# A change to a kernel

A Trainium2 kernel in raw Bass. Each change is traced through the code before it is run; then its result is given, and at the end why.

## The inputs

From the reference program:

~~~python
kernel_name = 'mk_prb_d1_jaxref_r4_a417ac'
_drawn_inputs = setup_inputs
def setup_inputs(seed: int=0):
    np.random.seed(seed)
    _w = jnp.asarray
    def _L0_attn_setup():
        import jax, jax.numpy as jnp
        import numpy as np
        D_MODEL = 256
        N_HEAD = 16
        HEAD_DIM = D_MODEL // N_HEAD
        key = jax.random.key(seed)
        k1, k2, k3 = jax.random.split(key, 3)
        x = jax.random.normal(k1, (2, 512, D_MODEL), dtype=jnp.float32)
        w_in = jax.random.normal(k2, (3 * D_MODEL, D_MODEL), dtype=jnp.float32) * (1.0 / np.sqrt(D_MODEL))
        w_out = jax.random.normal(k3, (D_MODEL, D_MODEL), dtype=jnp.float32) * (1.0 / np.sqrt(D_MODEL))
        return {'x': x, 'w_in': w_in, 'w_out': w_out}
    _L0_attn_in = _L0_attn_setup()
    def _L0_ffn_setup():
        import jax, jax.numpy as jnp
        import numpy as np
        DIM = 256
        def _reference_tuple_inner(x, W_r, W_k, W_v, mu_r, mu_k):
            B, T, C = x.shape
            x_prev = jnp.concatenate([jnp.zeros((B, 1, C), x.dtype), x[:, :-1, :]], axis=1)
            xr = mu_r * x + (1.0 - mu_r) * x_prev
            xk = mu_k * x + (1.0 - mu_k) * x_prev
            r = jax.nn.sigmoid(jnp.einsum('btc,dc->btd', xr, W_r))
            k = jnp.einsum('btc,dc->btd', xk, W_k)
            k_act = jnp.square(jax.nn.relu(k))
            out = r * jnp.einsum('btc,dc->btd', k_act, W_v)
            new_state = x[:, -1, :]
            return (out, new_state)
        key = jax.random.key(seed)
        ks = jax.random.split(key, 6)
        B, T, C = (8, 512, DIM)
        x = jax.random.normal(ks[0], (B, T, C), dtype=jnp.float32)
        s = 1.0 / np.sqrt(C)
        W_r = jax.random.uniform(ks[1], (C, C), jnp.float32, -s, s)
        W_k = jax.random.uniform(ks[2], (C, C), jnp.float32, -s, s)
        W_v = jax.random.uniform(ks[3], (C, C), jnp.float32, -s, s)
        mu_r = jax.random.uniform(ks[4], (C,), jnp.float32)
        mu_k = jax.random.uniform(ks[5], (C,), jnp.float32)
        return {'x': x, 'W_r': W_r, 'W_k': W_k, 'W_v': W_v, 'mu_r': mu_r, 'mu_k': mu_k}
    _L0_ffn_in = _L0_ffn_setup()
    _d = {'L0_attn_x': _L0_attn_in['x'], 'L0_attn_w_in': _L0_attn_in['w_in'], 'L0_attn_w_out': _L0_attn_in['w_out'], 'L0_ffn_W_r': _L0_ffn_in['W_r'], 'L0_ffn_W_k': _L0_ffn_in['W_k'], 'L0_ffn_W_v': _L0_ffn_in['W_v'], 'L0_ffn_mu_r': _L0_ffn_in['mu_r'], 'L0_ffn_mu_k': _L0_ffn_in['mu_k']}
    _x0 = _d['L0_attn_x']
    _d['L0_attn_x'] = jax.random.normal(jax.random.fold_in(jax.random.key(seed), 1), (2, 2048, 256), dtype=_x0.dtype)
    del _x0
    return _d
def setup_inputs(seed=0):
    import zlib
    import numpy as np
    out = dict(_drawn_inputs(seed))
    spreads = {}
    factors = {'L0_ffn_W_r': 3.308, 'L0_ffn_mu_r': 6.652}
    for name, (base, spread) in spreads.items():
        noise = np.random.default_rng([zlib.crc32(name.encode()), seed]).standard_normal(out[name].shape)
        drawn = base * np.exp(spread * noise) if base else spread * noise
        out[name] = jnp.asarray(drawn.astype(out[name].dtype))
    for name, factor in factors.items():
        out[name] = (out[name] * factor).astype(out[name].dtype)
    return out
~~~

## The kernel

This version passes the check below. Parts that the changes do not touch are left out, as marked.

~~~python
from contextlib import ExitStack
import concourse.bass as bass
from concourse import mybir
F32 = mybir.dt.float32
BF16 = mybir.dt.bfloat16
F32R = mybir.dt.float32r
ALU = mybir.AluOpType
ACT = mybir.ActivationFunctionType
AX_X = mybir.AxisListType.X
P = 128
B, T, C = 2, 2048, 256
H, HD = 16, 16
# ... lines 13 to 15 left out
CH = 512
NCH = T // CH
SUB = CH // P
NT = T // P
GH = 4
NG = H // GH
HW = 32
NEG = -1e30
LOWEST = -3e38
Q_PARTS = (0, 1, 0)
K_PARTS = (0, 0, 1)
ROWS = HD * len(Q_PARTS)
SHIFT_PARTS = 2
KROWS = ROWS + SHIFT_PARTS
HALF = 64
# ... lines 31 to 46 stand in the diff
KT0 = [SUB * u * (u + 1) // 2 for u in range(NCH + 1)]
KTILES = KT0[NCH]
SLOTS = KTILES * GH
OUT_AT = {**{(2, 8 + k): k for k in range(4)}, **{(3, k): 4 + k for k in range(16)}}
OUTS = B * NT
DIAGS = 8
# ... lines 53 to 55 left out
SRING = 3
MRING = 2
MBANKS = 2 * MRING
def piece(f):
    u = max(v for v in range(NCH) if PIECE0[v] <= f)
    js, pc = divmod(f - PIECE0[u], u + 1)
    j, s = divmod(js, SUB)
    return u, j, s, pc, (CH if pc < u else P * (s + 1))
def key_tiles(u):
    return SUB * (u + 1)
def first_query(u, kt):
# ... lines 67 to 79 stand in the diff
    return SPREAD[u, kt, half], KT0[u] + kt >= AHEAD_FROM
def score_uses(first, last):
    uses = []
    for u in range(NCH):
        for kt in range(key_tiles(u)):
            uses += [("scores", (KT0[u] + kt) * GH + at) for at in range(GH // 2)]
            if first and (u, kt) in FIRST_SV_AT:
# ... lines 87 to 94 stand in the diff
    return (score_uses(first, last).index((what, which)) + 2 * first) % SRING
def rows_of(h, rows):
    return slice(h // 2 * HALF, h // 2 * HALF + rows)
def pieces_beside_tokens(n, step):
    def until(at):
        return HEAD_START * min(max(0, at - PIECES_FROM), PIECES_UNTIL - PIECES_FROM) // (PIECES_UNTIL - PIECES_FROM)
    return range(until(n * TOKEN_STEPS + step), until(n * TOKEN_STEPS + step + 1))
def build(nc, x, w_in_t, w_r_t, w_k_t, w_v_t, w_out_t, mu_rk, out):
    parts_d = nc.dram_tensor("parts_d", [2, 2 * B, C, T], F32, kind="Internal").ap()
    vpad_d = nc.dram_tensor("vpad_d", [B * NG, P, NT, GH * HW], F32, kind="Internal").ap()
    ffn_d = nc.dram_tensor("ffn_d", [B * T, C], F32, kind="Internal").ap()
    with ExitStack() as whole:
        ident = whole.enter_context(nc.sbuf_tensor("ident", [P, P], F32))
        w_out_sb = whole.enter_context(nc.sbuf_tensor("w_out_sb", [P, CC, C], F32))
        consts_ready = whole.enter_context(nc.semaphore("consts_ready"))
        ops = Operands(nc, whole, parts_d, vpad_d)
        stores = Stores(nc, whole)
        block = whole.enter_context(nc.Block())
        stage_tokens(nc, block, x, w_in_t, w_r_t, w_k_t, w_v_t, w_out_t, mu_rk,
                     parts_d, vpad_d, ffn_d, ident, w_out_sb, consts_ready, ops, stores)
        with ExitStack() as ctx:
            attn_t = ctx.enter_context(nc.sbuf_tensor("attn_t", [P, B * CC, T], F32))
            stage_attention(nc, block, ops, stores, ident, attn_t, ffn_d, w_out_sb, out)
class Stores:
# ... lines 119 to 121 left out
    def __init__(self, nc, ctx):
        def sem(name):
            return ctx.enter_context(nc.semaphore(name))
# ... lines 125 to 137 left out
class Operands:
    def __init__(self, nc, ctx, parts_d, vpad_d):
        def sb(name, shape, dt=F32):
            return ctx.enter_context(nc.sbuf_tensor(name, shape, dt))
        def sem(name):
            return ctx.enter_context(nc.semaphore(name))
        self.LOADS = len(Q_PARTS) * 2 * 16
        self.q_op = sb("q_op", [P, 2, GH // 2, T], F32R)
        self.k_op = sb("k_op", [P, 2, GH // 2, T], F32R)
        self.v_sb = sb("v_sb", [P, 2, NT, GH * HW])
        self.after = sb("after", [P, NT, GH, HD])
        self.v_after = sb("v_after", [P, 2, NT, GH * HW])
        self.keys_after = sb("keys_after", [P, P])
        self.ones = sb("ones", [P, P])
        self.mask16 = sb("mask16", [P, 2, P], BF16)
        self.pick16 = sb("pick16", [P, 2, P], BF16)
# ... lines 154 to 160 stand in the diff
        self.v_loaded = [sem("v_loaded0"), sem("v_loaded1")]
        self.piece_ready, self.piece_reduced = sem("piece_ready"), sem("piece_reduced")
        self.max_ready = sem("max_ready")
        self.hi_ready, self.shift_ready = sem("shift_hi_ready"), sem("shift_ready")
# ... lines 165 to 173 stand in the diff
        pool.memset(self.ones[:], 1.0).then_inc(self.consts_set, 1)
        pool.memset(self.mask16[:], 0.0).then_inc(self.consts_set, 1)
        pool.memset(self.pick16[:], 0.0).then_inc(self.consts_set, 1)
# ... lines 177 to 179 left out
        pool.affine_select(out=self.keys_after[:], in_=self.ones[:], compare_op=ALU.is_gt, fill=0.0, base=0,
                           pattern=[[-1, P]], channel_multiplier=1).then_inc(self.consts_made, 1)
        for e in range(2):
            rows = slice(e * HALF, (e + 1) * HALF)
            for half in range(2):
                pool.wait_ge(self.consts_made, 1 + 4 * e + 2 * half)
                mask, pick = self.mask16[rows, half], self.pick16[rows, half]
                pool.affine_select(out=mask, in_=mask, compare_op=ALU.is_ge, fill=NEG, base=half * HALF,
                                   pattern=[[-1, P]], channel_multiplier=1).then_inc(self.consts_made, 1)
                pool.wait_ge(self.consts_made, 2 + 4 * e + 2 * half)
                pool.affine_select(out=pick, in_=pick, compare_op=ALU.not_equal, fill=1.0, base=half * HALF,
# ... lines 191 to 195 left out
        for half in range(2):
            counts = self.v_after[:, half].rearrange("p t (h w) -> p t h w", w=HW)[:, :, :, HD:HW]
            pool.iota(counts, pattern=[[-P, NT], [0, GH], [0, HW - HD]], base=T - 1, channel_multiplier=-1,
                      allow_small_or_imprecise_dtypes=True).then_inc(self.consts_made, 1)
    def place_ones(self, sp):
        sp.wait_ge(self.consts_set, 5)
        for e in range(2):
            rows = self.k_op[e * HALF + ROWS:e * HALF + KROWS].rearrange("r p j (n w) -> r (p j n) w", w=P).bitcast(F32)
            sp.dma_start(rows, self.ones[0:SHIFT_PARTS].unsqueeze(1).broadcast_to([SHIFT_PARTS, GH * NT, P])).then_inc(self.ones_placed, 16)
    def load_scores(self, sp, i, p):
        for r in range(len(Q_PARTS)):
            for e in range(2):
                rows = slice(e * HALF + r * HD, e * HALF + (r + 1) * HD)
                sp.dma_start(self.q_op[rows, p].bitcast(F32),
                             self.parts_in[Q_PARTS[r], 0, i, p, e]).then_inc(self.q_loaded[p], 16)
                sp.dma_start(self.k_op[rows, p].bitcast(F32),
                             self.parts_in[K_PARTS[r], 1, i, p, e]).then_inc(self.k_loaded[p], 16)
    def load_chunk(self, sp, c):
        cols = slice(c * CH, (c + 1) * CH)
        for r in range(len(Q_PARTS)):
            for e in range(2):
                rows = slice(e * HALF + r * HD, e * HALF + (r + 1) * HD)
                sp.dma_start(self.q_op[rows, 0, :, cols].bitcast(F32),
                             self.parts_in[Q_PARTS[r], 0, 0, 0, e][:, :, cols]).then_inc(self.chunk_loaded[c], 16)
                sp.dma_start(self.k_op[rows, 0, :, cols].bitcast(F32),
                             self.parts_in[K_PARTS[r], 1, 0, 0, e][:, :, cols]).then_inc(self.chunk_loaded[c], 16)
    def loaded(self, p, groups):
# ... lines 223 to 233 stand in the diff
        pool.wait_ge(self.v_loaded[p], 16 * loads)
        values = self.v_sb[:, p].rearrange("p t (h w) -> p t h w", w=HW)
        for j in range(NT - 2, -1, -1):
# ... lines 237 to 239 left out
    def score_piece(self, pe, ps_m, ring, f, p, base):
        u, j, s, pc, width = piece(f)
        pe.wait_ge(self.piece_reduced, base + f + 1 + MRING - ring)
        q0 = u * CH + s * P
        for e in (1, 0):
            rows = slice(e * HALF, e * HALF + ROWS)
            last = pe.matmul(ps_m[:, f % ring * 2 + e, 0:width], self.q_op[rows, p, j, q0:q0 + P],
                             self.k_op[rows, p, j, pc * CH:pc * CH + width], start=True, stop=(pc < u))
        if pc == u:
            for k in range(2):
                for e in (1, 0):
                    half = slice(e * HALF, (e + 1) * HALF)
                    last = pe.matmul(ps_m[:, f % ring * 2 + e, s * P + k * HALF:width], self.pick16[half, k],
                                     self.mask16[half, k, k * HALF:P], start=False, stop=(k == 1))
        last.then_inc(self.piece_ready, 1)
    def reduce_piece(self, dve, ps_m, ring, f, base):
        u, j, s, pc, width = piece(f)
        dve.wait_ge(self.piece_ready, base + f + 1)
        bank = f % ring * 2
        both = self.part_max[:, u].rearrange("p (e j s) c -> p e j s c", j=GH // 2, s=SUB)[:, :, j, s, pc]
        dve.tensor_reduce(both, ps_m[:, bank:bank + 2, 0:width], AX_X, ALU.max).then_inc(self.piece_reduced, 1)
    def max_step(self, dve, k, u, n, reduced):
        by_head = [self.shift[:, u, :, part].rearrange("p s h -> p h s") for part in range(SHIFT_PARTS)]
        if k == 0:
            dve.wait_ge(self.piece_reduced, reduced + MRING)
            dve.tensor_reduce(self.row_max[:, u].rearrange("p h s -> p (h s)"), self.part_max[:, u, :, 0:u + 2], AX_X,
                              ALU.max).then_inc(self.max_ready, 1)
        if k == 1:
            dve.wait_ge(self.max_ready, n + 1)
            dve.tensor_scalar(by_head[0].bitcast(F32R), self.row_max[:, u], -1.0, None, ALU.mult).then_inc(self.hi_ready, 1)
        if k == 2:
# ... lines 271 to 276 stand in the diff
            if k == 0 and close:
                for step in range(MAX_STEPS):
                    self.max_step(dve, step, u, n0 + u, base + PIECE0[u + 1])
            elif 0 <= k < MAX_STEPS and not (u == NCH - 1 or close):
                self.max_step(dve, k, u, n0 + u, base + PIECE0[u + 1])
def stage_tokens(nc, block, x, w_in_t, w_r_t, w_k_t, w_v_t, w_out_t, mu_rk,
                 parts_d, vpad_d, ffn_d, ident, w_out_sb, consts_ready, ops, stores):
    with ExitStack() as ctx:
        def sb(name, shape, dt=F32):
            return ctx.enter_context(nc.sbuf_tensor(name, shape, dt))
        def ps(name, shape):
            return ctx.enter_context(nc.psum_tensor(name, shape, F32))
        def sem(name):
            return ctx.enter_context(nc.semaphore(name))
# ... lines 291 to 306 left out
        xn_t = sb("xn_t", [P, CC, CH + 1])
        mixed = sb("mixed", [P, 2, CC, CH])
        parts = sb("parts", [P, 2, 2, 2 * CC, CH])
        v_pad = sb("v_pad", [P, 2, SUB, H, HW])
        k_act = sb("k_act", [P, CC, CH])
# ... lines 312 to 315 left out
        ps_m = ps("ps_pieces", [P, 2, CH])
# ... lines 317 to 335 left out
        def _(sp):
# ... lines 337 to 339 left out
            def batch(b, last):
                for c in range(NCH):
# ... lines 342 to 364 left out
                    for part in range(2):
                        dst = parts_d[part].rearrange("(z b) (cc p) t -> b p z cc t", b=B, p=P)
                        for z in range(2):
                            sp.dma_start(dst[b, :, z, :, c * CH:(c + 1) * CH],
                                         parts[:, par, part, z * CC:(z + 1) * CC]).then_inc(parts_stored[par], 16)
# ... lines 370 to 385 left out
            sp.sem_inc(ops.piece_reduced, MRING)
            for half in range(2):
                sp.sem_inc(ops.shift_loaded[half], ops.SHIFTS)
# ... lines 389 to 391 left out
        def _(pool):
# ... lines 393 to 405 left out
            pool.memset(ident[:], 0.0).then_inc(setup_done, 1)
# ... lines 407 to 410 left out
            pool.memset(v_pad[:, :, :, :, HD:HW], 1.0).then_inc(setup_done, 1)
# ... lines 412 to 440 left out
        def _(dve):
# ... lines 442 to 502 left out
        def _(act):
# ... lines 504 to 506 left out
            def keep_tokens(n, first):
                act.wait_ge(xt_ready, n + 1)
                act.copy(xn_t[:, :, 0:1], zeros[:] if first else xn_t[:, :, CH:CH + 1]).then_inc(halo_ready, 1)
                act.wait_ge(halo_ready, n + 1)
                act.copy(xn_t[:, :, 1:CH + 1], ps_xt[:]).then_inc(xn_t_ready, 1)
            def high_part(n, par, j):
                act.wait_ge(qk_ready, n * 4 + j + 1)
                act.activation(parts[:, par, 0, j].bitcast(F32R), ps_qk[:, j % 2], ACT.Copy,
                               scale=SCALE if j < CC else 1.0).then_inc(hi_ready, 1)
            def keep_v(n, par, half):
# ... lines 517 to 525 stand in the diff
                    n = b * NCH + c
                    stores = b * 2 + c // 2
# ... lines 528 to 535 stand in the diff
                    high_part(n, par, 2)
                    high_part(n, par, 3)
                    if not (last and c == NCH - 1):
# ... lines 539 to 546 stand in the diff
                        act.activation(ffn[:, par, half * 2:half * 2 + 2], ps_vr[:, half], ACT.Sigmoid).then_inc(gate_ready, 1)
                    if not (last and c == NCH - 1):
                        keep_tokens(n + 1, c == NCH - 1)
# ... lines 550 to 555 left out
        def _(pe):
            def turn_tokens(n):
# ... lines 558 to 560 left out
                for cc in range(CC):
                    for s in range(SUB):
                        last = pe.transpose(ps_xt[:, cc, s * P:(s + 1) * P], xn[:, s, cc * P:(cc + 1) * P], ident[:])
                last.then_inc(xt_ready, 1)
            def project_qk(n, j):
# ... lines 566 to 569 left out
                for cc in range(CC):
                    last = pe.matmul(ps_qk[:, j % 2], w_in_sb[:, cc, j * P:(j + 1) * P],
                                     xn_t[:, cc, 1:CH + 1], start=(cc == 0), stop=(cc == CC - 1))
                last.then_inc(qk_ready, 1)
            def two_tiles(psum, half, lhs, weights):
                for s in range(2):
                    for cc in range(CC):
                        t = half * 2 + s
# ... lines 578 to 591 stand in the diff
                    some = pieces_beside_tokens(*at)
                    for f in some:
                        if f == 0:
# ... lines 595 to 605 stand in the diff
                    for j in range(2):
                        project_qk(n, j)
                        pieces(c, j)
                    for half in range(2):
                        pe.wait_ge(gate_ready, n * 2 + half + 1)
                        two_tiles(ps_vr[:, half], half, xn_t[:, :, 1:CH + 1], w_in_sb[:, :, 2 * C:3 * C]).then_inc(v_ready, 1)
# ... lines 612 to 642 left out
def stage_attention(nc, block, ops, stores, ident, attn_t, ffn_d, w_out_sb, out):
    with ExitStack() as ctx:
        def sb(name, shape, dt=F32):
            return ctx.enter_context(nc.sbuf_tensor(name, shape, dt))
        def ps(name, shape):
            return ctx.enter_context(nc.psum_tensor(name, shape, F32))
        def sem(name):
            return ctx.enter_context(nc.semaphore(name))
        probs = sb("probs", [P, PRING, CH])
        masked_weight = sb("masked_weight", [P, NCH, GH * SUB])
        diag_weight = sb("diag_weight", [P, 2, GH * SUB, P])
        sums = sb("sums", [P, 2, CH])
        turned = sb("turned", [P, CH])
        inv_denom = sb("inv_denom", [P, CH // HW])
        normed = sb("normed", [P, 2, CH])
        ps_s = ps("ps_s", [P, SRING, CH])
        ps_m = ps("ps_m", [P, MBANKS, CH])
        ps_o = ps("ps_o", [P, CH])
        weight_ready, diag_ready = sem("weight_ready"), sem("diag_ready")
        suffix_ready, v_after_ready = sem("suffix_ready"), sem("v_after_ready")
        scores_ready, probs_ready, probs_masked, probs_used = (
            sem("scores_ready"), sem("probs_ready"), sem("probs_masked"), sem("probs_used"))
# ... lines 665 to 670 left out
        y_ready, total_ready = sem("y_ready"), sem("total_ready")
        ffn_tiles = ffn_d.rearrange("(n s p) c -> n p s c", s=SUB, p=P)
        out_tiles = out.rearrange("(n s p) c -> n p s c", s=SUB, p=P)
        passed = sem("passed_mask")
# ... lines 675 to 682 stand in the diff
                 for buf in (v_sb, v_after) for half in range(ORING // 2)]
        def unit_of(i, p, u):
            return (i * 2 + p) * NCH + u
# ... lines 686 to 688 left out
        def _(sp):
            def keep_normed(i, p, u):
                sp.wait_ge(normed_ready, unit_of(i, p, u) + 3)
                for h in range(GH):
                    row = (p * GH + h) * HD
                    sp.dma_start(attn_t[row:row + HD, i, u * CH:(u + 1) * CH],
                                 normed[h * HW:h * HW + HD, u % 2]).then_inc(normed_stored[u % 2], 16)
# ... lines 696 to 698 left out
            def group(i, p, first=False, last=False):
# ... lines 700 to 705 left out
                ops.place_shift(sp, p, 2, unit_of(i, p, 2))
                if not last:
                    sp.wait_ge(masked_done, unit_of(i, p, 0) + 1)
                    sp.wait_ge(probs_used, weighed_to(unit_of(i, p, 0)))
# ... lines 710 to 712 left out
                ops.place_shift(sp, p, 3, unit_of(i, p, 3))
# ... lines 714 to 716 left out
                if not last:
                    ops.place_shift(sp, 1 - p, 0, unit_of(i, p, NCH))
# ... lines 719 to 726 left out
            sp.sem_inc(probs_ready, SRING)
# ... lines 728 to 738 left out
            for s in normed_stored:
                sp.wait_ge(s, STORES * (1 + B * NG * NCH // 2))
# ... lines 741 to 743 left out
        def _(pool):
            def spread_weight(u, n):
# ... lines 746 to 748 left out
                for d in range(DIAGS):
                    some = slice(d * GH * SUB // DIAGS, (d + 1) * GH * SUB // DIAGS)
# ... lines 751 to 757 left out
            def group(i, p, first=False, last=False):
                G = i * 2 + p
                for u in range(NCH):
                    if u == 2 and not last:
                        pool.wait_ge(v_after_ready, G * 4 + 4)
                        ops.add_up_after(pool, 1 - p, G + 1, i + 1 + p)
                    if last and u == 1:
                        pool.wait_ge(masked_done, unit_of(i, p, 0) + 1)
                        pool.wait_ge(probs_used, weighed_to(unit_of(i, p, 0)))
# ... lines 767 to 771 left out
                    if u == NCH - 1 and not last:
                        spread_weight(0, unit_of(i, p, NCH))
                    for kt in range(SUB * u, SUB * u + SUB):
                        for h in range(GH):
                            slot = (KT0[u] + kt) * GH + h
                            pool.wait_ge(probs_ready, G * SLOTS + slot + 1 + SRING)
                            pool.sem_inc(passed, 1)
                            blk = probs[:, slot % PRING, 0:P]
# ... lines 780 to 783 left out
                    if u < NCH - 1:
                        spread_weight(u + 1, unit_of(i, p, u + 1))
# ... lines 786 to 794 left out
        def _(act):
            def weight(n, u):
                act.wait_ge(max_ready, n + 1)
                act.activation(masked_weight[:, u], row_max[:, u].rearrange("p h s -> p (h s)"), ACT.Exp,
                               scale=-1.0).then_inc(weight_ready, 1)
            def keep_suffix(p, quad, n, bank):
# ... lines 801 to 810 stand in the diff
                act.wait_ge(normed_ready, n + 1)
                act.copy(sums[:, par], ps_o[:]).then_inc(sums_ready, 1)
            def group(i, p, first=False, last=False):
                G = i * 2 + p
                for u in range(NCH):
                    nxt = NCH if u == NCH - 1 else 0
                    for kt in range(key_tiles(u)):
                        width = CH - first_query(u, kt)
                        act.wait_ge(probs_used, G * KTILES + KT0[u] + kt + 1)
                        for h in range(GH):
                            slot = (KT0[u] + kt) * GH + h
                            act.wait_ge(scores_ready, G * SLOTS + slot + 1)
                            act.activation(probs[:, slot % PRING, 0:width],
                                           ps_s[:, bank_of("scores", slot, first, last), 0:width], ACT.Exp).then_inc(probs_ready, 1)
                            if h != GH // 2 - 1:
                                continue
                            if first and (u, kt) in FIRST_SV_AT:
                                keep_suffix(0, FIRST_SV_AT[u, kt], FIRST_SV_AT[u, kt],
                                            bank_of("own suffix", FIRST_SV_AT[u, kt], first, last))
# ... lines 830 to 840 stand in the diff
                    keep_sums(unit_of(i, p, NCH - 1), 1)
            stores.parts_and_values(act)
            for u in range(2):
                weight(u, u)
# ... lines 845 to 850 left out
        def _(dve):
            def norm_step(k, n, par, stored):
                blocks = turned[:].rearrange("p (b w) -> p b w", w=HW)
                if k == 0:
                    if n == 0:
                        stores.ffn(dve)
                    dve.wait_ge(normed_ready, n + 2)
                    dve.wait_ge(sums_ready, n + 2)
                    dve.transpose(turned[:], sums[:, par]).then_inc(turned_ready, 1)
                if k == 1:
                    dve.wait_ge(turned_ready, n + 1)
                    dve.reciprocal(inv_denom[:], blocks[:, :, HD]).then_inc(denom_ready, 1)
                if k == 2:
                    dve.wait_ge(denom_ready, n + 1)
                    dve.tensor_tensor(blocks[:, :, 0:HD], blocks[:, :, 0:HD],
                                      inv_denom[:].unsqueeze(2).broadcast_to([P, CH // HW, HD]), ALU.mult).then_inc(divided, 1)
                if k == 3:
                    dve.wait_ge(divided, n + 1)
                    dve.wait_ge(normed_stored[par], (stored + 1) * STORES)
                    dve.transpose(normed[:, par], turned[:]).then_inc(normed_ready, 1)
            def add_tile(k):
                n, t = divmod(k, SUB)
                dve.wait_ge(ffn_loaded[n % ORING], 16 * (n // ORING + 1))
                dve.wait_ge(y_ready, k + 1)
                dve.tensor_tensor(total[n % ORING][:, t], total[n % ORING][:, t], ps_m[:, k % MBANKS, 0:C],
                                  ALU.add).then_inc(total_ready, 1)
            def group(i, p, first=False, last=False):
                G = i * 2 + p
                for u in range(NCH):
                    for hs in range(key_tiles(u) * GH):
                        some, ahead = pieces_at(u, hs // GH, hs % GH // 2)
                        if hs % 2 == 0 and not (ahead and last):
                            base = (G + ahead) * PIECES
# ... lines 884 to 893 stand in the diff
                    for k in range(NORM_STEPS):
                        norm_step(k, unit_of(i, p, NCH - 1), 1, G * (NCH // 2) + (NCH - 1) // 2)
                    for k in range(len(OUT_AT), OUTS):
# ... lines 897 to 903 left out
        def _(pe):
            def wait_for_bank(what, which, i, p, first, last):
                uses = score_uses(first, last)
                G = i * 2 + p
                at = uses.index((what, which)) - SRING
                if at < 0:
                    if not first:
                        pe.wait_ge(probs_ready, G * SLOTS + at + 1 + SRING)
                elif uses[at][0] == "scores":
# ... lines 913 to 928 stand in the diff
                values = v_sb[:, p, tiles].rearrange("p s (h w) -> p (s h) w", w=HW)[:, :, 0:HD]
                width = SUB * GH * HD
                pe.matmul(ps_s[:, bank, 0:width], keys_after[:], values, start=True, stop=False)
                pe.matmul(ps_s[:, bank, 0:width], ones[:], after[:, tiles].rearrange("p s h d -> p (s h d)"),
                          start=False, stop=True).then_inc(suffix_ready, 1)
            def score_tile(u, kt, at, i, p, first, last):
                slot = (KT0[u] + kt) * GH + at
                h = HEAD_AT[at]
                rows = rows_of(h, KROWS)
                q0 = first_query(u, kt)
                wait_for_bank("scores", slot, i, p, first, last)
                pe.matmul(ps_s[:, bank_of("scores", slot, first, last), 0:CH - q0], k_op[rows, p, h % 2, kt * P:(kt + 1) * P],
                          q_op[rows, p, h % 2, u * CH + q0:(u + 1) * CH], start=True, stop=True).then_inc(scores_ready, 1)
            def weigh_values(p, u, kt, G):
                n = G * NCH + u
                if kt == 0:
                    pe.wait_ge(sums_ready, n + 1)
                if kt < SUB * u:
                    pe.wait_ge(probs_ready, G * SLOTS + (KT0[u] + kt + 1) * GH + SRING)
                else:
                    pe.wait_ge(probs_masked, n * (SUB * GH) + (kt - SUB * u + 1) * GH)
                q0 = first_query(u, kt)
                for at, h in enumerate(HEAD_AT):
                    last = pe.matmul(ps_o[h * HW:(h + 1) * HW, q0:CH], v_sb[:, p, kt, h * HW:(h + 1) * HW],
                                     probs[:, ((KT0[u] + kt) * GH + at) % PRING, 0:CH - q0],
                                     start=(kt == 0), stop=(kt == key_tiles(u) - 1))
                last.then_inc(probs_used, 1)
            def masked_keys(p, u, G):
                pe.wait_ge(diag_ready, (G * NCH + u + 1) * DIAGS)
                pe.wait_ge(v_after_ready, G * 4 + 4)
                for s in range(SUB):
                    for h in range(GH):
                        last = pe.matmul(ps_o[h * HW:(h + 1) * HW, s * P:(s + 1) * P],
                                         v_after[:, p, u * SUB + s, h * HW:(h + 1) * HW],
                                         diag_weight[:, u % 2, h * SUB + s], start=False, stop=False)
                last.then_inc(masked_done, 1)
            def finish_unit(p, u, G, step):
                weigh_values(p, u, key_tiles(u) - LAG + step, G)
            def output_tile(k):
                n, t = divmod(k, SUB)
                b, c = divmod(n, NCH)
                if k < MBANKS:
                    pe.wait_ge(ops.piece_reduced, B * NG * PIECES + MRING)
                else:
                    pe.wait_ge(total_ready, k + 1 - MBANKS)
                pe.wait_ge(normed_stored[c % 2], ((b + 1) * NG * (NCH // 2) - (NCH // 2 - 1 - c // 2) + 1) * STORES)
                for cc in range(CC):
                    last = pe.matmul(ps_m[:, k % MBANKS, 0:C], attn_t[:, b * CC + cc, c * CH + t * P:c * CH + (t + 1) * P],
                                     w_out_sb[:, cc], start=(cc == 0), stop=(cc == CC - 1))
                last.then_inc(y_ready, 1)
            def between_scores(i, p, u, kt, first, last):
                G = i * 2 + p
                nxt = NCH if u == NCH - 1 else 0
                if kt == LAG - 1 and u > 0:
                    masked_keys(p, u - 1, G)
                elif kt == LAG - 1 and not first:
                    masked_keys(1 - p, NCH - 1, G - 1)
                if last and (u, kt) in OUT_AT:
                    output_tile(OUT_AT[u, kt])
                if first and (u, kt) in FIRST_SV_AT:
                    wait_for_bank("own suffix", FIRST_SV_AT[u, kt], i, p, first, last)
                    sum_suffix(0, FIRST_SV_AT[u, kt], 0, bank_of("own suffix", FIRST_SV_AT[u, kt], first, last))
# ... lines 991 to 1000 stand in the diff
                    pe.wait_ge(q_loaded[p], ops.loaded(p, i + 1))
                    pe.wait_ge(k_loaded[p], ops.loaded(p, i + 1))
                for u in range(NCH):
                    nxt = NCH if u == NCH - 1 else 0
                    pe.wait_ge(shift_loaded[u % 2], (G * (NCH // 2) + u // 2 + 2) * SHIFTS)
                    for kt in range(key_tiles(u)):
                        for at in range(GH):
                            score_tile(u, kt, at, i, p, first, last)
                            some, ahead = pieces_at(u, kt, at // 2)
                            if at % 2 == 0 and not (ahead and last):
                                for f in some:
# ... lines 1012 to 1014 left out
                                    ops.score_piece(pe, ps_m, MRING, f, 1 - p if ahead else p, (G + ahead) * PIECES)
                            if at == GH // 2 - 1:
                                between_scores(i, p, u, kt, first, last)
                            if at == GH - 1:
                                if kt >= LAG:
                                    weigh_values(p, u, kt - LAG, G)
                                elif u > 0:
                                    finish_unit(p, u - 1, G, kt)
                                elif not first:
                                    finish_unit(1 - p, NCH - 1, G - 1, kt)
                if last:
                    masked_keys(p, NCH - 1, G)
                    for step in range(LAG):
                        finish_unit(p, NCH - 1, G, step)
# ... lines 1029 to 1033 left out
            pe.wait_ge(ops.piece_reduced, HEAD_START + MRING)
# ... lines 1035 to 1063 left out
~~~

## The check

Each version is built for the chip and then run in the instruction-level simulator with its race detector on. The run must end, and the outputs must be finite and agree with the reference within bounds. A version can fail by a data race, a semaphore race, a deadlock, NaN or inf, wrong values, a read of memory that it has not written, or a refusal by the build. The simulator fills memory that was never written with NaN and refuses most reads of bytes that still belong to an earlier tile. The race detector takes semaphore waits and drains, with what follows from them, as order. Queue order serves between TensorE's matmuls and transposes, except in the row-tile case below; on another engine it does not order a compute instruction's write after an earlier compute instruction's read, whatever the distance. It also counts as data races, when nothing orders them, two engines on one PSUM bank and 32-partition quadrant, reads included; two matmuls from different row tiles of one tiling mode into one bank and quadrant; and two Pool instructions in which different Q7 cores both read or both write the same 16 partitions, the cores being counted from each operand's start partition. A wait on an engine's compute instruction covers its earlier compute instructions. Most reads of SBUF or PSUM bytes last written under another tensor's name are refused, padding included.

## Change 1, to the kernel above

~~~diff
--- before.py
+++ after.py
@@ -31,16 +31,15 @@
 HEAD_AT = (0, 2, 1, 3)
 PIECE0 = [SUB * (GH // 2) * u * (u + 1) // 2 for u in range(NCH + 1)]
 PIECES = PIECE0[NCH]
-AHEAD_FROM = 19
+AHEAD_FROM = 17
 HALVES = 2
 TOKEN_STEPS = 12
 PIECES_FROM = TOKEN_STEPS + 8
 PIECES_UNTIL = B * NCH * TOKEN_STEPS - 2
-TOKEN_SHIFT_AT = {(6, 0): 0, (6, 6): 1}
-SHIFT_AT = {(3, 3): 0, (3, 10): 1, (1, 2): 2, (2, 8): 3}
+WEIGHT_AT = {(3, 3): 0, (3, 10): 1, (1, 2): 2, (2, 8): 3}
 SV_AT = {(3, 2): 0, (3, 4): 1, (3, 7): 2, (3, 9): 3}
 FIRST_SV_AT = {(0, 0): 0, (0, 1): 1, (0, 2): 2, (0, 3): 3}
-MAX_STEPS = 3
+MAX_STEPS = 4
 NORM_STEPS = 4
 LAG = 2
 NORM_AT = GH * LAG + 1
@@ -67,13 +66,7 @@
     return P * max(0, kt - SUB * u)
 def spread_pieces():
     halves = [(u, kt, half) for u in range(NCH) for kt in range(key_tiles(u)) for half in range(HALVES)]
-    halves = halves[AHEAD_FROM * HALVES:] + halves[:AHEAD_FROM * HALVES]
-    room = [CH + 2 * (CH - first_query(u, kt)) for u, kt, _ in halves]
-    load = [P // 2 + piece(f)[4] for f in range(PIECES)]
-    behind = [sum(load[:f]) + load[f] // 2 for f in range(PIECES)]
-    until = [sum(room[:k + 1]) for k in range(len(halves))]
-    at = [next(k for k in range(len(halves)) if behind[f] * until[-1] < until[k] * sum(load)) for f in range(PIECES)]
-    return {where: [f for f in range(PIECES) if at[f] == k] for k, where in enumerate(halves)}
+    return {halves[(AHEAD_FROM * HALVES + f) % PIECES]: [f] for f in range(PIECES)}
 SPREAD = spread_pieces()
 HEAD_START = sum(len(SPREAD[u, kt, half]) for u, kt, half in SPREAD if KT0[u] + kt >= AHEAD_FROM)
 def pieces_at(u, kt, half):
@@ -87,8 +80,6 @@
                 uses.append(("own suffix", FIRST_SV_AT[u, kt]))
             if (u, kt) in SV_AT and not last:
                 uses.append(("suffix", SV_AT[u, kt]))
-            if (u, kt) in SHIFT_AT and not (u == NCH - 1 and last):
-                uses.append(("shift", SHIFT_AT[u, kt]))
             uses += [("scores", (KT0[u] + kt) * GH + at) for at in range(GH // 2, GH)]
     return uses
 def bank_of(what, which, first, last):
@@ -154,7 +145,7 @@
         self.part_max = sb("part_max", [P, NCH, GH * SUB, NCH + 1])
         self.row_max = sb("row_max", [P, NCH, GH, SUB])
         self.shift = sb("shift", [P, NCH, SUB, SHIFT_PARTS, GH])
-        self.shift_t = sb("shift_t", [SHIFT_PARTS * GH, 2, CH])
+        self.shift_t = sb("shift_t", [P, 2, HW])
         self.consts_set, self.consts_made = sem("consts_set"), sem("consts_made")
         self.q_loaded = [sem("q_loaded0"), sem("q_loaded1")]
         self.k_loaded = [sem("k_loaded0"), sem("k_loaded1")]
@@ -165,9 +156,10 @@
         self.after_ready = sem("after_ready")
         self.ones_placed = sem("ones_placed")
         self.chunk_loaded = [sem(f"chunk_loaded{c}") for c in range(NCH)]
-        self.shift_turned, self.shift_t_ready = sem("shift_turned"), sem("shift_t_ready")
+        self.shift_t_ready, self.shift_stored = sem("shift_t_ready"), sem("shift_stored")
         self.shift_loaded = [sem("shift_loaded0"), sem("shift_loaded1")]
         self.SHIFTS = SHIFT_PARTS * 2 * 16
+        self.shift_d = nc.dram_tensor("shift_d", [2, SHIFT_PARTS, 2, GH // 2, CH], F32, kind="Internal").ap()
         self.parts_in = parts_d.rearrange("r (z b) (cc g e j d) t -> r z (b cc) g e d j t", b=B, cc=CC, g=2, e=2, j=GH // 2)
         self.v_in = vpad_d.rearrange("(i g) p t f -> i g p t f", g=2)
     def set_constants(self, pool):
@@ -223,11 +215,16 @@
         return (groups - (p == 0)) * self.LOADS
     def place_shift(self, sp, p, u, n):
         sp.wait_ge(self.shift_t_ready, n + 1)
+        sp.wait_ge(self.shift_loaded[u % 2], (n // 2 + 1) * self.SHIFTS)
+        by_block = self.shift_d[u % 2].rearrange("r e j (s b w) -> b s (r e j) w", s=SUB, w=HW)
+        for b in range(P // HW):
+            sp.dma_start(by_block[b], self.shift_t[b * HW:(b + 1) * HW, u % 2]).then_inc(self.shift_stored, 16)
+        sp.wait_ge(self.shift_stored, (n + 1) * (P // HW) * 16)
         for part in range(SHIFT_PARTS):
             for e in range(2):
-                row, at = e * HALF + ROWS + part, part * GH + e * 2
+                row = e * HALF + ROWS + part
                 sp.dma_start(self.q_op[row:row + 1, p, :, u * CH:(u + 1) * CH].bitcast(F32),
-                             self.shift_t[at:at + 2, u % 2]).then_inc(self.shift_loaded[u % 2], 16)
+                             self.shift_d[u % 2, part, e].unsqueeze(0)).then_inc(self.shift_loaded[u % 2], 16)
     def load_values(self, sp, i, p):
         sp.dma_start(self.v_sb[:, p], self.v_in[i, p]).then_inc(self.v_loaded[p], 16)
     def add_up_after(self, pool, p, n, loads):
@@ -271,6 +268,11 @@
             dve.wait_ge(self.hi_ready, n + 1)
             dve.scalar_tensor_tensor(by_head[1], self.row_max[:, u], -1.0, by_head[0], ALU.mult,
                                      ALU.subtract).then_inc(self.shift_ready, 1)
+        if k == 3:
+            dve.wait_ge(self.shift_ready, n + 1)
+            if n >= 2:
+                dve.wait_ge(self.shift_stored, (n - 1) * (P // HW) * 16)
+            dve.transpose(self.shift_t[:, u % 2], self.shift[:, u].rearrange("p s r h -> p (s r h)")).then_inc(self.shift_t_ready, 1)
     def after_piece(self, dve, f, n0, base, close):
         for u in range(NCH):
             k = f + 1 - PIECE0[u + 1]
@@ -517,9 +519,6 @@
                 act.wait_ge(v_ready, n * 2 + half + 1)
                 act.copy(v_pad[:, par, 2 * half:2 * half + 2, :, 0:HD],
                          ps_vr[:, half].rearrange("p s (h d) -> p s h d", d=HD)).then_inc(v_pad_ready, 1)
-            def keep_shift(u):
-                act.wait_ge(ops.shift_turned, u + 1)
-                act.copy(ops.shift_t[:, u], ps_m[0:SHIFT_PARTS * GH, 0]).then_inc(ops.shift_t_ready, 1)
             def batch(b, last):
                 for c in range(NCH):
                     par = c % 2
@@ -528,8 +527,6 @@
                     act.wait_ge(parts_stored[par], stores * PARTS_STORED + CREDIT)
                     high_part(n, par, 0)
                     high_part(n, par, 1)
-                    if (n, 0) in TOKEN_SHIFT_AT:
-                        keep_shift(TOKEN_SHIFT_AT[n, 0])
                     act.wait_ge(v_stored[par], stores * (SUB * 16) + CREDIT)
                     keep_v(n, par, 0)
                     keep_v(n, par, 1)
@@ -539,8 +536,6 @@
                         take_root(n + 1)
                     act.wait_ge(kt_ready, n + 1)
                     act.activation(k_act[:], ps_xt[:], ACT.Relu).then_inc(relu_ready, 1)
-                    if (n, 6) in TOKEN_SHIFT_AT:
-                        keep_shift(TOKEN_SHIFT_AT[n, 6])
                     act.wait_ge(ffn_stored[par], stores * 16 + CREDIT)
                     for half in range(2):
                         act.wait_ge(r_ready, n * 2 + half + 1)
@@ -578,14 +573,6 @@
                         last = pe.matmul(psum[:, s], lhs[:, cc, t * P:(t + 1) * P], weights[:, cc],
                                          start=(cc == 0), stop=(cc == CC - 1))
                 return last
-            piece_behind_turn = {pieces_beside_tokens(*at).stop: u for at, u in TOKEN_SHIFT_AT.items()}
-            def turn_shift(u, pieces_before):
-                pe.wait_ge(ops.shift_ready, u + 1)
-                pe.wait_ge(ops.piece_reduced, pieces_before + MRING)
-                for s in range(SUB):
-                    last = pe.transpose(ps_m[0:SHIFT_PARTS * GH, 0, s * P:(s + 1) * P],
-                                        ops.shift[:, u, s].rearrange("p r h -> p (r h)"), ident[:])
-                last.then_inc(ops.shift_turned, 1)
             def batch(b, last_batch):
                 def pieces(c, step):
                     at = (b * NCH + c, step)
@@ -595,11 +582,7 @@
                             pe.wait_ge(ops.consts_made, 10)
                         if f in PIECE0:
                             pe.wait_ge(ops.chunk_loaded[PIECE0.index(f)], 2 * ops.LOADS)
-                        if f in piece_behind_turn:
-                            pe.wait_ge(ops.shift_t_ready, piece_behind_turn[f] + 1)
                         ops.score_piece(pe, ps_m, 1, f, 0, 0)
-                    if at in TOKEN_SHIFT_AT:
-                        turn_shift(TOKEN_SHIFT_AT[at], some.stop)
                 for c in range(NCH):
                     n = b * NCH + c
                     pe.wait_ge(xn_t_ready, n + 1)
@@ -675,8 +658,7 @@
         STORES = GH * 16
         USED = PRING // GH
         q_op, k_op, v_sb, after, v_after = ops.q_op, ops.k_op, ops.v_sb, ops.after, ops.v_after
-        keys_after, ones, row_max, shift, shift_t = ops.keys_after, ops.ones, ops.row_max, ops.shift, ops.shift_t
-        shift_turned, shift_t_ready, shift_loaded, SHIFTS = ops.shift_turned, ops.shift_t_ready, ops.shift_loaded, ops.SHIFTS
+        keys_after, ones, row_max, shift_loaded, SHIFTS = ops.keys_after, ops.ones, ops.row_max, ops.shift_loaded, ops.SHIFTS
         q_loaded, k_loaded, after_ready, max_ready, shift_ready = (
             ops.q_loaded, ops.k_loaded, ops.after_ready, ops.max_ready, ops.shift_ready)
         total = [buf[:, 0, half * 8:half * 8 + 8].rearrange("p (s a) f -> p s (a f)", s=SUB)
@@ -801,10 +783,6 @@
                 act.wait_ge(suffix_ready, n + 1)
                 act.copy(v_after[:, p, quad * SUB:(quad + 1) * SUB].rearrange("p s (h w) -> p (s h) w", w=HW)[:, :, 0:HD],
                          ps_s[:, bank, 0:SUB * GH * HD].rearrange("p (f d) -> p f d", d=HD)).then_inc(v_after_ready, 1)
-            def keep_shift(u, n, earlier, bank):
-                act.wait_ge(shift_turned, n + 1)
-                act.wait_ge(shift_loaded[u % 2], (earlier + 1) * SHIFTS)
-                act.copy(shift_t[:, u % 2], ps_s[0:SHIFT_PARTS * GH, bank]).then_inc(shift_t_ready, 1)
             def keep_sums(n, par):
                 act.wait_ge(masked_done, n + 2)
                 act.wait_ge(probs_used, weighed_to(n + 1))
@@ -830,11 +808,8 @@
                             if (u, kt) in SV_AT and not last:
                                 keep_suffix(1 - p, SV_AT[u, kt], (G + 1) * 4 + SV_AT[u, kt],
                                             bank_of("suffix", SV_AT[u, kt], first, last))
-                            if (u, kt) in SHIFT_AT and not (nxt and last):
-                                v = SHIFT_AT[u, kt]
-                                weight(unit_of(i, p, v + nxt), v)
-                                keep_shift(v, unit_of(i, p, v + nxt), (G + (nxt > 0)) * (NCH // 2) + v // 2,
-                                           bank_of("shift", v, first, last))
+                            if (u, kt) in WEIGHT_AT and not (nxt and last):
+                                weight(unit_of(i, p, WEIGHT_AT[u, kt] + nxt), WEIGHT_AT[u, kt])
                         if kt == LAG - 1 and not (first and u == 0):
                             keep_sums(unit_of(i, p, u - 1), (u - 1) % 2)
                 if last:
@@ -884,10 +859,10 @@
                             for f in some:
                                 ops.reduce_piece(dve, ps_m, MRING, f, base)
                                 ops.after_piece(dve, f, unit_of(i, p, NCH * ahead), base, f + 1 == PIECES)
-                        norm, between = divmod(hs - NORM_AT, HALVES)
-                        if 0 <= norm < NORM_STEPS and not between and not (first and u == 0):
-                            norm_step(norm, unit_of(i, p, u - 1), (u - 1) % 2,
-                                      G * (NCH // 2) + (u - 1) // 2)
+                        for back, since in ((1, hs), (2, hs + key_tiles(u - 1) * GH)):
+                            k, between = divmod(since - NORM_AT, GH)
+                            if 0 <= k < NORM_STEPS and not between and u - back >= -1 and not (first and u < back):
+                                norm_step(k, unit_of(i, p, u - back), (u - back) % 2, unit_of(i, p, u - back) // 2)
                         if last and hs % GH == GH - 1 and (u, hs // GH) in OUT_AT:
                             add_tile(OUT_AT[u, hs // GH])
                 if last:
@@ -913,16 +888,8 @@
                     pe.wait_ge(probs_ready, G * SLOTS + uses[at][1] + 1 + SRING)
                 elif uses[at][0] == "own suffix":
                     pe.wait_ge(v_after_ready, uses[at][1] + 1)
-                elif uses[at][0] == "suffix":
+                else:
                     pe.wait_ge(v_after_ready, (G + 1) * 4 + uses[at][1] + 1)
-                else:
-                    pe.wait_ge(shift_t_ready, unit_of(i, p, uses[at][1] + (NCH if uses[at][1] < 2 else 0)) + 1)
-            def turn_shift(u, n, bank):
-                pe.wait_ge(shift_ready, n + 1)
-                for s in range(SUB):
-                    last = pe.transpose(ps_s[0:SHIFT_PARTS * GH, bank, s * P:(s + 1) * P],
-                                        shift[:, u, s].rearrange("p r h -> p (r h)"), ident[:])
-                last.then_inc(shift_turned, 1)
             def sum_suffix(p, quad, n, bank):
                 pe.wait_ge(after_ready, (n + 1) * (NT - 1))
                 tiles = slice(quad * SUB, (quad + 1) * SUB)
@@ -991,10 +958,6 @@
                 if (u, kt) in SV_AT and not last:
                     wait_for_bank("suffix", SV_AT[u, kt], i, p, first, last)
                     sum_suffix(1 - p, SV_AT[u, kt], G + 1, bank_of("suffix", SV_AT[u, kt], first, last))
-                if (u, kt) in SHIFT_AT and not (nxt and last):
-                    v = SHIFT_AT[u, kt]
-                    wait_for_bank("shift", v, i, p, first, last)
-                    turn_shift(v, unit_of(i, p, v + nxt), bank_of("shift", v, first, last))
             def group(i, p, first=False, last=False):
                 G = i * 2 + p
                 if not first:
~~~

### Trace

1. The diff, in order.
 - Constants: `AHEAD_FROM` 17, `WEIGHT_AT` replaces `SHIFT_AT` and `TOKEN_SHIFT_AT`, `MAX_STEPS` 4.
 - `spread_pieces`: one piece per half key tile.
 - `score_uses`: the "shift" uses leave the `ps_s` bank ring.
 - `shift_t` becomes [P, 2, 32]. `shift_turned` goes, `shift_stored` and the DRAM tensor `shift_d` come.
 - `place_shift`: SBUF to `shift_d` to `q_op`.
 - `max_step`: k == 3, a VectorE transpose into `shift_t`.
 - Token stage: `keep_shift`, `turn_shift` and their waits on `ps_m` removed.
 - ScalarE attention: only `weight` remains at those places.
 - VectorE: `norm_step` spaced by 4, with carry-over into the next unit.
 - TensorE: `turn_shift` removed, `wait_for_bank` loses its shift branch.

2. Pieces. There are 40 key tiles, so 80 halves; `PIECE0` is 0, 8, 24, 48, 80. Piece f sits at half (34 + f) % 80. Pieces 0 to 45 are ahead, so `HEAD_START` is 46. Unit 0 finishes at f = 7 (tile 20) and its k == 3 falls at f = 10 (tile 22). Unit 1 finishes at f = 23 (tile 28), k == 3 at f = 26 (tile 30). Unit 2 finishes at f = 47 (tile 0 of its own group), k == 3 at tile 2. Unit 3 closes at f = 79 (tile 16). `WEIGHT_AT` reads them at tiles 27, 34, 6 and 20, each after its maximum. The counts agree.

3. Is the transposed layout right? `shift[:, u]` is 4 * 2 * 4 = 32 columns, (s r h). The Trainium skill's VectorE page says its transpose works on 32×32 blocks, so row b*32 + (s r h), column w, holds query s*128 + b*32 + w. `by_block[b]` is [s, (r e j), w] over CH = (s b w), and h = e*2 + j as in `part_max`. The addresses match. Source [32, 32] and destination [4, 8, 32] have 1024 elements each; the old copy also mixed ranks, [1, 2, 512] against [2, 512]. Whether the builder takes this split is not printed, so a small doubt stays.

4. Can `shift_t` be overwritten too early? Unit n waits `shift_stored` >= (n - 1) * 64, exactly what units 0 to n - 2 add at 4 * 16 each. For n = 2 that is 64. Is it a deadlock? Unit (G+1, 0) reaches it at tile 22 and needs (G, 2) stored, but TensorE already needed that load at tile 12. Unit (G, 3) at tile 16 needs (G, 1), needed at tile 4. No cycle follows from the printed waits.

5. `shift_d` reuse: `place_shift` waits `shift_loaded[u % 2]` >= (n // 2 + 1) * 64, the credit plus all earlier units of that parity. For n = 0 the credit of 64 comes from `sp.sem_inc(ops.shift_loaded[half], ops.SHIFTS)`. The reads wait `(n + 1) * (P // HW) * 16`, all stores. On VectorE, rewriting `shift[:, u]` follows a `max_ready` wait on an instruction issued after the old transpose, which covers it. These close.

6. Norm steps: since = 9, 13, 17, 21. Unit 0 has 16 half-steps, so k = 0, 1 run there, and k = 2, 3 run in u = 1 at hs = 1 and 5 with back = 2. For u = 0 back = 2 gives u - 2 = -2 and is skipped. For u = 2 and 3 the carried `since` starts at 32, past 21. The stored argument `unit // 2` equals the old expression. Each step runs once.

7. Token stage: `ps_m` is now used only by pieces, each held by `piece_reduced`. With 46 pieces over 74 steps, f = 8 falls near n = 2, after chunk 1 was computed. The load lines are left out, so their position cannot be checked.

8. Does the `ps_s` ring still meet across groups? Line: `return (score_uses(first, last).index((what, which)) + 2 * first) % SRING`, with SRING = 3. Every group after the first starts at bank 0. Uses per middle group were 160 scores + 4 suffix + 4 shift = 168, divisible by 3. The first group had 160 + 4 + 4 + 4 = 172, plus the offset 2 gives 174, also divisible. Both closed the ring.

9. Now: the first group has 160 + 4 + 4 = 168 uses, and with the offset 170, which leaves 2. Its last three uses, slots 157, 158 and 159 (the last suffix was at (3, 9)), have indices 165, 166, 167 and banks 167 % 3 = 2, 168 % 3 = 0, 169 % 3 = 1. Group 1 still begins with slots 0, 1, 2 in banks 0, 1, 2. A middle group has 164 uses: last three indices 161, 162, 163, banks 2, 0, 1, the same misfit.

10. Does a wait cover it? For slot 0 of group 1, `at` = 0 - 3 = -3, and TensorE waits `probs_ready` >= 160 - 3 + 1 + 3 = 161. With the 3 credits that is 158 exponentials, slots 0 to 157. Bank 0 is still being read by ScalarE for slot 158, whose finish raises the count to 162. Slot 1 waits 162, slot 158, but bank 1 belongs to slot 159. Only slot 2 is covered.

11. Could another wait on TensorE close it? The last `weigh_values` of group 0 before this is for kt = 13, reaching slots 148 to 151 through `probs_masked`. `shift_loaded[0]` for the next unit 0 comes from max steps finished at tile 22; the q and k loads have no printed link to slot 158. Pieces wait on VectorE, whose reductions wait on TensorE. `finish_unit` runs only after group 1's scores. Nothing orders slot 158's ScalarE read before the new matmul into bank 0.

12. The Trainium skill's PSUM page says TensorE writing and ScalarE reading one bank and quadrant together is a collision, with no arbitration. The removed shift uses had also been padding the ring to a multiple of 3, while the offset and the at < 0 branch kept assuming it. The misfit is present on every schedule at the first group boundary. The shape doubt in step 3 is weaker. Forecast: a data race on `ps_s` between the score matmul of group 1 and the exponential of group 0's slot 158.

Verdict before the run: it fails with a data race (chance of passing: 6 in 100).

### Result

The version failed with a data race.

~~~text
PsumBankConflict: PSUM bank conflict (core 0): PE WRITE(ps_s) and the earlier Activation READ(ps_s) both use PSUM bank 0, partitions 0-31, and nothing orders them: the earlier instruction is Activation instruction #272 and engine PE is only synchronized with Activation instructions through #271.
Prior Instruction I-5030 : ACT Activation wait:S[scores_ready]>=159 out=[dt.float32@probs_set+7168:[[8192, 128], [1, 128]]] in=[dt.float32@ps_s_set:[[1536, 128], [1, 128]], 0, 1, 0] func=ActivationFunctionType.Exp  update:S[probs_ready]++1
Current Instruction I-10631 :  PE Matmult wait:S[probs_ready]>=161 out=[dt.float32@ps_s_set:[[1536, 128], [1, 512]]] in=[dt.float32r@q_op_set+4096:[[8192, 50], [1, 512]], dt.float32r@k_op_set+4096:[[8192, 50], [1, 128]]] start_tensor_calc=True stop_tensor_calc=True tile_size=(64, 128) tile_position=(0, 0)  update:S[scores_ready]++1
~~~

## Trying a fix

Steps 9 and 10 found this fault. In the message, Activation waits `scores_ready` >= 159: slot 158 of group 0, reading bank 0. PE waits `probs_ready` >= 161 for slot 0 of group 1, so 162 is missing. A repair can match the boundary waits to the final banks 2, 0, 1.

~~~diff
--- before.py
+++ after.py
@@ -884,5 +884,5 @@
                 if at < 0:
                     if not first:
-                        pe.wait_ge(probs_ready, G * SLOTS + at + 1 + SRING)
+                        pe.wait_ge(probs_ready, G * SLOTS + min(at + 2, 0) + SRING)
                 elif uses[at][0] == "scores":
                     pe.wait_ge(probs_ready, G * SLOTS + uses[at][1] + 1 + SRING)
~~~

Slot 0 now waits 162 (slot 158), slots 1 and 2 wait 163 (slot 159), counted at group 1. Groups of 168 uses with offset 2 and of 164 uses both end in banks 2, 0, 1, so every boundary is covered. The awaited exponentials need only scores already issued, so no new cycle appears. The remaining risk is a fault further on in the left-out `sp` order, or in the carried norm steps. Chance of passing: 77 in 100.

The patched version passed the check.

The run confirms that waits of 162 and 163 close the group boundaries in the simulator; the patched version was not run on a chip. The patch cures the fault, giving up slot 0's overlap with the exponential of slot 158 and slot 1's with that of 159. "need only scores already issued" is false: the tile also waits `act.wait_ge(probs_used, ...)`, which slot 157 already needed.

## Why change 1 failed

`wait_for_bank` counts three uses back, which is the bank's last use only if the ring runs on across groups. Before the change, 174 and 168 places, both multiples of `SRING`, made that true although `bank_of` restarts each group.

The rule comes from the message and the PSUM page: TensorE writing and ScalarE reading one bank and quadrant collide without arbitration. A chip could be harmed too (not run): where the two accesses overlap in time, the page gives an error status and wrong data for the reader, here the probabilities.

The trace in hindsight. The forecast was right. Steps 8 to 10 decided it.

Step 6 is false in "For u = 2 and 3 the carried `since` starts at 32": for u = 3 it starts at 12 * 4 = 48. Its conclusion stands, since both pass 21.

Step 3's doubt about the copy's split is settled: the version built, and the patched version keeps it. Step 7 rested on left-out load lines, and step 11 in part on unprinted q and k loads; the message confirms that nothing ordered the pair.

To carry over. When a change adds or removes uses of a ring of banks whose position restarts for each group, recount the uses per group modulo the ring size, and check the first waits of the next group against the bank's real last reader.
